# A change to a kernel

A Trainium2 kernel in raw Bass. Each change is traced through the code before it is run; then its result is given, and at the end why.

## The inputs

From the reference program:

~~~python
kernel_name = 'mk_seq_postln_d1_jaxref_r8_f2b1ae'
~~~

The reference program's inputs, by name, type and shape:

~~~text
L0_attn_hidden_states: float32 [2, 512, 512]
L0_attn_w_in: float32 [1284, 512]
L0_attn_conv_w: float32 [768, 4]
L0_attn_conv_b: float32 [768]
L0_attn_A_log: float32 [4]
L0_attn_D: float32 [4]
L0_attn_dt_bias: float32 [4]
L0_attn_w_out: float32 [512, 512]
L0_attn_ln1_w: float32 [512]
L0_attn_ln2_w: float32 [512]
L0_attn_gate_w: float32 [1792, 512]
L0_attn_up_w: float32 [1792, 512]
L0_attn_down_w: float32 [512, 1792]
L0_ffn_w_gate: float32 [1376, 512]
L0_ffn_w_up: float32 [1376, 512]
L0_ffn_w_down: float32 [512, 1376]
~~~

## The kernel

This version passes the check below. Parts that the changes do not touch are left out, as marked.

~~~python
from contextlib import ExitStack
import numpy as np
import concourse.bass as bass
from concourse import mybir
F32 = mybir.dt.float32
F32R = mybir.dt.float32r
BF16 = mybir.dt.bfloat16
ALU = mybir.AluOpType
ACT = mybir.ActivationFunctionType
P = 128
NB, L, D = 2, 512, 512
KD = D // P
NC = L // P
NT = NB * NC
H = 4
NX = 2 + H
NZ = H
TAPS = 4
FM = 1792 // P
I = 1376
FF = -(-I // P)
NIN = (NX + NZ) // 2
EPS = 1e-5
RAW = 2 * KD * P
MASKED = -3.0e38
DN_FIRST = 9
def build_schedule():
    steps, loads = [], []
    def load(kind, *which):
        loads.append((kind, *which))
        return ("load", len(loads) - 1)
    def scan_parts(b):
        parts = []
        for r in range(NC + 2):
            state = [("state", b, r - 1)] if 1 <= r <= NC else []
            enter = [("chunk", b, r)] if r < NC else []
            norm = [("norm2", b, r - 2)] if r >= 2 else []
            decay = [("decay", b, r)] if r < NC else []
            if r + 1 < NC:
                decay.append(("until", b, r + 1))
            leave = [("outproj", b, r - 1)] if 1 <= r <= NC else []
            turn = [("turn2", b, r - 2)] if r >= 2 else []
            parts += [([], state + enter, norm), (decay, turn + leave, [])]
        return parts
    steps += [("norm1", t) for t in range(NC)]
    steps += [("turn1", 0), ("turn1", 1), ("prepare",), ("turn1", 2), ("turn1", 3), load("in", 0)]
    steps += [("norm1", 4), ("norm1", 5), ("dt", 0), load("in", 1), ("norm1", 6), ("norm1", 7), ("dtturn", 0)]
    steps.append(load("in", 2))
    parts = scan_parts(0)
    for j in range(NX + NZ):
        before, after, last = parts.pop(0) if j >= NX + NZ - 2 else ([], [], [])
        steps += before + [("inproj", 0, j)]
        if j in (0, 2):
            steps.append(load("in", 3 + j // 2))
        if j == 4:
            steps.append(("until", 0, 0))
        if 3 <= j < 3 + NC:
            steps.append(("turn1", NC + j - 3))
        if j in (5, 6):
            steps.append(load("out", j - 5))
        if j == NX + NZ - 2:
            steps.append(("dt", 1))
        if j == NX + NZ - 1:
            steps.append(("dtturn", 1))
        steps += after + [("conv", 0, j)] + last
    sums = [("sumgu", f) for f in range(FF)] + [("sumdn", p) for p in range(FF // 2 + 1)]
    for j in range(NX + NZ):
        before, after, last = parts.pop(0)
        steps += before + [("inproj", 1, j)] + after + [("conv", 1, j)] + last
        if j % 2 == 1 and j < NX + NZ - 2:
            steps.append(load(*sums.pop(0)))
        if j >= NX + NZ - 2:
            steps.append(load("gu", 0, j - (NX + NZ - 2)))
        if j == NX:
            steps.append(("until", 1, 0))
    assert not parts
    parts = scan_parts(1)
    steps += sum(parts.pop(0), [])
    for f in range(FM):
        before, after, last = parts.pop(0) if parts else ([], [], [])
        steps.append(load("gu", 0, f + 2) if f + 2 < FM else load("dn", 0, f + 2 - FM))
        steps += before + [("gateup", 0, f)] + after + last
        if sums:
            steps.append(load(*sums.pop(0)))
        if f >= FM - 2:
            steps.append(("act", 0, f + 2 - FM))
    steps.append(("scales",))
    tern = [("qgu", f) for f in range(FF)] + [("qdn", p) for p in range(FF // 2 + 1)]
    for f in range(FM):
        if f % 2 == 0:
            p = f // 2 + 2
            steps.append(load("dn", 0, p) if p < FM // 2 else load("gu", 1, p - FM // 2))
        if f + 2 < FM:
            steps.append(("act", 0, f + 2))
        steps.append(("down", 0, f))
        if f % 2 == 1:
            steps.append(load(*tern.pop(0)))
    between = [("ln1", 0), ("ln1", 1), ("ln1x", 0), ("ln1", 2), ("ln1x", 1), ("ln1t", 0), ("ln1", 3), ("ln1x", 2),
               ("ln1t", 1), ("ln1x", 3), ("ln1t", 2), ("ln1t", 3)]
    for f in range(FM):
        steps.append(load("gu", 1, f + 2) if f + 2 < FM else load("dn", 1, f + 2 - FM))
        steps.append(("gateup", 1, f))
        if f == 0:
            steps += between[:4]
            between = between[4:]
        elif between:
            steps += between[:2]
            between = between[2:]
        if f >= FM - 2:
            steps.append(("act", 1, f + 2 - FM))
        if f % 2 == 1:
            steps.append(load(*tern.pop(0)))
    for f in range(FM):
        if f % 2 == 0 and f // 2 + 2 < FM // 2:
            steps.append(load("dn", 1, f // 2 + 2))
        if f + 2 < FM:
            steps.append(("act", 1, f + 2))
        steps.append(("down", 1, f))
        if f in (1, FM - 3, FM - 2):
            steps.append(load(*tern.pop(0)))
    between = [("ln1", 4), ("ln1", 5), ("ln1x", 4), ("ln1", 6), ("ln1x", 5), ("ln1t", 4), ("ln1", 7), ("ln1x", 6),
               ("ln1t", 5), ("ln1x", 7), ("ln1t", 6), ("ln1t", 7)]
    for b in range(NB):
# ... lines 124 to 138 left out
SCHEDULE, LOADS = build_schedule()
RAW_SLOTS = 3
WST_SLOTS = 3
ACT_SLOTS = 4
IN_ON_DVE = 2
INPROJ = [n for n, w in enumerate(LOADS) if w[0] == "in"]
SPLITS = [n for n, w in enumerate(LOADS) if w[0] in ("out", "gu", "dn")]
STREAMED = [n for n in SPLITS if LOADS[n][0] in ("gu", "dn")]
def psum_jobs():
    a, b = [], []
    for s in SCHEDULE:
        kind, at = s[0], s[1:]
        if kind == "dt":
            a.append(("dt", *at))
        elif kind == "inproj":
            a.append(("in", *at))
        elif kind == "gateup":
            a += [("g", *at), ("u", *at)]
        elif kind == "ffn":
            a += [("fg", *at), ("fu", *at)]
        elif kind in ("turn1", "ln1t", "scales", "dtturn"):
            b.append((kind, *at))
        elif kind == "chunk":
# ... lines 162 to 164 left out
        elif kind in ("outproj", "turn2", "ffndown"):
            b.append((kind, *at))
        elif kind == "down" and at[1] == 0:
            b += [("down", at[0], c) for c in range(NC)]
    return {j: n for n, j in enumerate(a)}, {j: n for n, j in enumerate(b)}
JOB_A, JOB_B = psum_jobs()
def layer_kernel(nc, hidden, w_in, w_dt, conv_w, conv_b, a_log, d_skip, dt_bias, w_out, ln1_w, ln2_w,
                 w_gu, w_dn, f_gu, f_dn, out):
    with ExitStack() as ctx:
        def sb(name, shape, dt=F32, scope=ctx):
            return scope.enter_context(nc.sbuf_tensor(name, shape, dt))
        def sem(name):
            return ctx.enter_context(nc.semaphore(name))
# ... lines 178 to 189 left out
        dtb_sb = sb("dtb_sb", [P, H])
        convw_sb = sb("convw_sb", [P, NX, TAPS])
        convb_sb = sb("convb_sb", [P, NX])
        minus_half = sb("minus_half", [P, 1])
        sq = sb("sq", [P, 2 * NT])
# ... lines 195 to 209 left out
        win_l = sb("win_l", [P, NIN, RAW], F32R, first)
        xbc0 = sb("xbc0", [P, NX, L], F32, first)
        sz0 = sb("sz0", [P, NZ, L], F32, first)
        first.close()
# ... lines 214 to 256 left out
        xbc, sz = (xbc0, xbc1), (sz0, sz1)
        psA = ctx.enter_context(nc.psum_tensor("psA", [P, 4, 512], F32))
        psB = ctx.enter_context(nc.psum_tensor("psB", [P, 4, 512], F32))
# ... lines 260 to 265 left out
        low_ready = sem("low_ready")
# ... lines 267 to 290 left out
        xbc_ready = sem("xbc_ready")
# ... lines 292 to 311 left out
        def bank_a(job):
            return psA[:, JOB_A[job] % 4, :]
        def bank_b(job):
            return psB[:, JOB_B[job] % 4, :]
        def freed_a(job):
            return a_free[JOB_A[job] % 4], JOB_A[job] // 4 + 1
        def freed_b(job):
            return b_free[JOB_B[job] % 4], JOB_B[job] // 4 + 1
        def heads(tile):
            return tile.rearrange("p (h q) -> p h q", h=H)
        def chunk(c):
            return slice(c * P, (c + 1) * P)
        def load_number(*load):
            return LOADS.index(load)
        def split_count(*load):
            return SPLITS.index(load_number(*load)) + 1
        def in_split(i):
            return (in_low_ready, i + 1) if i < IN_ON_DVE else (in_low_late, i + 1 - IN_ON_DVE)
        def ternary_down(f):
            return q_dn[:, f, :] if f < DN_FIRST else q_dn_end[:, f - DN_FIRST, :]
        def streamed(*load):
            return slot_parts(STREAMED.index(load_number(*load)) % WST_SLOTS)
        def slot_parts(slot):
            tile = wst[:, slot] if slot < WST_SLOTS - 1 else wst_end[:]
            return tile[:, 0, :], tile[:, 1, :]
        def raw_arrived(eng, n):
            eng.wait_ge(raw_loaded[n % RAW_SLOTS], 16 * (n // RAW_SLOTS + 1))
        def split_parts(n):
            kind, *at = LOADS[n]
            if kind == "in":
                return win_h[:, at[0], :], win_l[:, at[0], :]
            if kind == "out":
                return wout_h[:, at[0], :], wout_l[:, at[0], :]
            return slot_parts(STREAMED.index(n) % WST_SLOTS)
        def down_used(n):
            b, f = divmod(n, FM)
            if f == FM - 1:
                return b_done, JOB_B[("down", b, NC - 1)] + 1
            return act_free, (FM - 1) * b + f + 1
        def streamed_used(i):
            kind, b, f = LOADS[STREAMED[i]]
            return (a_done, JOB_A[("u", b, f)] + 1) if kind == "gu" else down_used(FM * b + 2 * f + 1)
        TERN = [n for n, w in enumerate(LOADS) if w[0] in ("qgu", "qdn")]
        SUMS = [n for n, w in enumerate(LOADS) if w[0] in ("sumgu", "sumdn")]
        TURNS = [s for s in SCHEDULE if s[0] in ("turn1", "turn2", "ln1t")]
        NORMS = [s for s in SCHEDULE if s[0] in ("norm1", "outproj", "ln1", "ln2")]
        N_CONST = 16 * 6
        def norm_number(step):
            return NORMS.index(step)
        def tile_of(step):
            return step[1] if len(step) == 2 else NC * step[1] + step[2]
        def raw_used(n):
            if n in SPLITS:
                return low_ready, SPLITS.index(n) + 1
            if n in INPROJ:
                return in_split(INPROJ.index(n))
            if n in TERN:
                return tern_ready, TERN.index(n) + 1
            return sum_ready, sum(sum_parts(m) for m in SUMS[:SUMS.index(n) + 1])
        def sum_parts(n):
            return 2 if LOADS[n][0] == "sumgu" else down_width(LOADS[n][1]) // D
        def down_width(p):
            return RAW if 2 * p + 1 < FF else D
# ... lines 375 to 377 left out
            def load_x(t):
                sp.dma_start(x[:, t, :], hidden[t]).then_inc(x_loaded[t], 16)
# ... lines 380 to 409 left out
        def _(pool):
            chain = [0]
            def link(ins):
                chain[0] += 1
                ins.then_inc(pool_chain, 1)
                pool.wait_ge(pool_chain, chain[0])
            def reciprocal_deviation(step, mean_square, factor):
                i = norm_number(step)
                link(nc.gpsimd.tensor_scalar(var[:, i:i + 1], mean_square, factor, EPS, ALU.mult, ALU.add))
                nc.gpsimd.tensor_tensor(rstd[:, i:i + 1], var[:, i:i + 1], minus_half[:], ALU.pow)\
                    .then_inc(rstd_ready, 1)
# ... lines 421 to 437 left out
            def prepare():
                pool.wait_ge(consts_loaded, N_CONST)
                pool.wait_ge(wdt_ready, 2)
                nc.gpsimd.tensor_tensor(wdt[:, :, H:2 * H], wdt_raw[:], wdt[:, :, 0:H].bitcast(F32), ALU.subtract)\
                    .then_inc(wdt_ready, 1)
                nc.gpsimd.tensor_tensor(heads(diag_d[:]), ident[:].bitcast(F32).unsqueeze(1).to_broadcast([P, H, P]),
                                        dskip_sb[:].unsqueeze(2).to_broadcast([P, H, P]), ALU.mult)\
                    .then_inc(diag_ready, 1)
            def low_part_of_input(n):
                high, low = split_parts(n)
                pool.wait_ge(in_high_ready, INPROJ.index(n) + 1)
                raw_arrived(pool, n)
                nc.gpsimd.tensor_tensor(low, raw[:, n % RAW_SLOTS, :], high.bitcast(F32), ALU.subtract)\
                    .then_inc(in_low_late, 1)
            def up_to_query(t):
                b, c = t // NC, t % NC
                pool.wait_ge(dt_ready, b + 1)
                if t >= 1:
                    last = ((t - 1) // NC, (t - 1) % NC)
                    pool.wait_ge(b_done, JOB_B[("csb" if last[1] > 0 else "seg", *last)] + 1)
                for to, part in ((until_h, adt_h), (until_l, adt_l)):
                    nc.gpsimd.tensor_tensor(
                        heads(to[:]), tri[:].unsqueeze(1).to_broadcast([P, H, P]),
                        part[:, b, H * c:H * c + H].bitcast(F32).unsqueeze(2).to_broadcast([P, H, P]),
                        ALU.mult).then_inc(until_ready, 1)
            for step in SCHEDULE:
                kind, at = step[0], step[1:]
                if kind == "load" and at[0] in SPLITS:
                    n = at[0]
                    high, low = split_parts(n)
                    pool.wait_ge(high_ready, SPLITS.index(n) + 1)
                    raw_arrived(pool, n)
                    if n in STREAMED and STREAMED.index(n) >= WST_SLOTS:
                        pool.wait_ge(*streamed_used(STREAMED.index(n) - WST_SLOTS))
                    nc.gpsimd.tensor_tensor(low, raw[:, n % RAW_SLOTS, :], high.bitcast(F32), ALU.subtract)\
                        .then_inc(low_ready, 1)
                elif kind == "norm1":
                    pool.wait_ge(sq_ready, at[0] + 1)
                    reciprocal_deviation(step, sq[:, at[0]:at[0] + 1], 1.0 / D)
                elif kind == "prepare":
                    prepare()
                elif kind == "load" and at[0] in INPROJ[IN_ON_DVE:]:
                    low_part_of_input(at[0])
                elif kind == "until":
                    up_to_query(tile_of(step))
                elif kind == "decay":
                    b, c = at
                    t = NC * b + c
                    if c < NC - 1:
# ... lines 487 to 489 left out
                        if i >= 1:
                            before = (b, c - 1) if c else (b - 1, NC - 2)
                            pool.wait_ge(b_done, JOB_B[("st", *before)] + 1)
                        nc.gpsimd.tensor_tensor(heads(xs[:]), xnbn[:, 0:P].unsqueeze(1).to_broadcast([P, H, P]),
                                                wend[:, t % 2, :].unsqueeze(2).to_broadcast([P, H, P]), ALU.mult)\
                            .then_inc(xs_ready, 1)
                    if c > 0:
                        i = (NC - 1) * b + c - 1
                        pool.wait_ge(*freed_b(("csb", b, c)))
                        pool.wait_ge(xbc_ready, NX * (b + 1))
                        nc.gpsimd.tensor_tensor(heads(ecs[:]), heads(ecs[:]), xbc[b][:, 2:NX, chunk(c)], ALU.mult)\
                            .then_inc(cs_scaled, 1)
                    pool.wait_ge(*freed_b(("cb", b, c)))
                    pool.wait_ge(diag_ready, 1)
                    nc.gpsimd.tensor_tensor(decay[:], decay[:], diag_d[:], ALU.add).then_inc(att_ready, 1)
                elif kind == "outproj":
                    t = tile_of(step)
                    i = NT + t
                    pool.wait_ge(sq_ready, i + 1)
                    reciprocal_deviation(step, sq[:, i:i + 1], 1.0 / D)
                    pool.wait_ge(*freed_b(step))
                    nc.gpsimd.tensor_tensor(x[:, t, :], x[:, t, :], nrm[:, t % 2, :], ALU.add).then_inc(u_ready, 1)
                elif kind in ("ln1", "ln2"):
                    t = tile_of(step)
                    i = t if kind == "ln1" else NT + t
                    pool.wait_ge(bn_ready, i + 1)
                    reciprocal_deviation(step, mv[:, i, 1:2], 1.0)
                elif kind == "inter":
                    b, f = at
                    n = FF * b + f
                    pool.wait_ge(inth_ready, n + 1)
                    pool.wait_ge(*freed_a(("fu", b, f)))
                    nc.gpsimd.tensor_tensor(int_l[:, f, :], prod_t[:, n % 2, :], int_h[:, f, :].bitcast(F32),
                                            ALU.subtract).then_inc(int_ready, 1)
        @block.scalar
        def _(s):
            def prepare():
                s.wait_ge(consts_loaded, N_CONST)
                s.wait_ge(wdt_ready, 1)
                nc.scalar.activation(wdt[:, :, 0:H], wdt_raw[:], ACT.Copy).then_inc(wdt_ready, 1)
                nc.scalar.activation(aneg[:], alog_sb[:], ACT.Exp).then_inc(aexp_ready, 1)
            def conv_silu(b, j):
                s.wait_ge(*freed_a(("in", b, j)))
                nc.scalar.activation(xbc[b][:, j, :], xbc[b][:, j, :], ACT.Silu).then_inc(xbc_ready, 1)
            sums = 0
            for step in SCHEDULE:
                kind, at = step[0], step[1:]
                if kind == "load" and at[0] in INPROJ + SPLITS:
                    n = at[0]
                    high, _ = split_parts(n)
                    raw_arrived(s, n)
                    if n in STREAMED and STREAMED.index(n) >= WST_SLOTS:
                        s.wait_ge(*streamed_used(STREAMED.index(n) - WST_SLOTS))
                    nc.scalar.activation(high, raw[:, n % RAW_SLOTS, :], ACT.Copy)\
                        .then_inc(in_high_ready if n in INPROJ else high_ready, 1)
                elif kind == "load" and LOADS[at[0]][0] in ("sumgu", "sumdn"):
                    n = at[0]
                    what, f = LOADS[n]
                    raw_arrived(s, n)
                    if what == "sumgu":
                        parts = [(slice(0, RAW // 2), f), (slice(RAW // 2, RAW), FF + f)]
                    else:
                        wide = down_width(f)
                        parts = [(slice(k, k + D), None) for k in range(0, wide, D)]
                    for cols, col in parts:
                        if col is None:
                            col = 2 * FF + sums
                            sums += 1
                        nc.scalar.activation(raw[:, n % RAW_SLOTS, cols], raw[:, n % RAW_SLOTS, cols], ACT.Abs,
                                             accum_out=absum[:, col:col + 1]).then_inc(sum_ready, 1)
                elif kind == "norm1":
                    t = at[0]
                    s.wait_ge(x_loaded[t], 16)
                    nc.scalar.activation(xn[:, t, :], x[:, t, :], ACT.Square, accum_out=sq[:, t:t + 1])\
                        .then_inc(sq_ready, 1)
                elif kind == "prepare":
                    prepare()
                elif kind in ("turn1", "turn2", "ln1t"):
                    t = tile_of(step)
                    s.wait_ge(b_done, JOB_B[step] + 1)
                    nc.scalar.activation(xT_h[:, :, chunk(t)], bank_b(step).rearrange("p (k q) -> p k q", k=KD),
                                         ACT.Copy).then_inc(xTh_ready, 1)
                elif kind == "dt":
                    b = at[0]
                    s.wait_ge(a_done, JOB_A[("dt", b)] + 1)
                    nc.scalar.activation(nrm[0:2 * H, b, :], bank_a(("dt", b))[0:2 * H, :], ACT.Copy)\
                        .then_inc(freed_a(("dt", b))[0], 1)
                elif kind == "dtturn":
                    b = at[0]
                    s.wait_ge(dte_in, b + 1)
                    nc.scalar.activation(dtw[:, 2, :], dtw[:, 1, :], ACT.Exp).then_inc(dte_out, 1)
                    s.wait_ge(dtl_in, b + 1)
                    nc.scalar.activation(dtw[:, 4, :], dtw[:, 3, :], ACT.Ln).then_inc(dtl_out, 1)
                elif kind == "inproj":
                    b, j = at
                    job = ("in", b, j)
                    s.wait_ge(a_done, JOB_A[job] + 1)
                    if j < NX:
                        nc.scalar.activation(xbc[b][:, j, :], bank_a(job), ACT.Identity, bias=convb_sb[:, j:j + 1],
                                             scale=convw_sb[:, j, TAPS - 1:TAPS]).then_inc(conv_begun, 1)
                    else:
                        sem_free, _ = freed_a(job)
                        nc.scalar.activation(sz[b][:, j - NX, :], bank_a(job), ACT.Silu).then_inc(sem_free, 1)
                    if 1 <= j <= NX:
                        conv_silu(b, j - 1)
                elif kind == "chunk":
                    b, c = at
                    t = NC * b + c
                    s.wait_ge(b_done, JOB_B[("xb", b, c)] + 1)
                    if t >= 1:
                        s.wait_ge(b_done, JOB_B[("y", (t - 1) // NC, (t - 1) % NC)] + 1)
                    nc.scalar.activation(xnbn[:], bank_b(("xb", b, c))[:, 0:2 * P], ACT.Copy)\
                        .then_inc(freed_b(("xb", b, c))[0], 1)
                    s.wait_ge(b_done, JOB_B[("seg", b, c)] + 1)
                    nc.scalar.activation(decay[:], bank_b(("seg", b, c)), ACT.Exp)\
                        .then_inc(freed_b(("seg", b, c))[0], 1)
                    if c > 0:
                        job = ("csb", b, c)
                        s.wait_ge(b_done, JOB_B[job] + 1)
                        nc.scalar.activation(gend[:, t % 2, :], heads(bank_b(job))[:, :, P - 1], ACT.Exp)\
                            .then_inc(gend_ready, 1)
                        s.wait_ge(gend_ready, (NC - 1) * b + c)
                        nc.scalar.activation(ecs[:], bank_b(job), ACT.Exp).then_inc(freed_b(job)[0], 1)
                elif kind == "state":
                    t = tile_of(step)
                    s.wait_ge(*freed_b(("y", *at)))
                    if t >= 1:
                        s.wait_ge(sq_ready, NT + t)
                    nc.scalar.activation(yt_h[:], yt[:], ACT.Copy).then_inc(yth_done, 1)
                elif kind == "outproj":
                    t = tile_of(step)
                    s.wait_ge(*freed_b(step))
                    nc.scalar.activation(yt_h[:], nrm[:, t % 2, :], ACT.Square,
                                         accum_out=sq[:, NT + t:NT + t + 1]).then_inc(sq_ready, 1)
                elif kind == "gateup":
                    b, f = at
                    n = FM * b + f
                    job = ("g", b, f)
                    s.wait_ge(a_done, JOB_A[job] + 1)
                    if n >= 2:
                        s.wait_ge(*freed_a(("u", (n - 2) // FM, (n - 2) % FM)))
                    nc.scalar.activation(silu_t[:, n % 2, :], bank_a(job), ACT.Silu).then_inc(freed_a(job)[0], 1)
                elif kind == "act":
                    b, f = at
                    n = FM * b + f
                    s.wait_ge(*freed_a(("u", b, f)))
                    if n >= ACT_SLOTS:
                        s.wait_ge(*down_used(n - ACT_SLOTS))
                    nc.scalar.activation(act_hl[:, n % ACT_SLOTS, 0, :], act[:, f, :], ACT.Copy).then_inc(acth_ready, 1)
                elif kind == "ffn":
# ... lines 640 to 645 left out
                    if n >= 2:
                        s.wait_ge(*freed_a(("fu", (n - 2) // FF, (n - 2) % FF)))
                    nc.scalar.activation(gate_t[:, n % 2, :], bank_a(job), ACT.Copy).then_inc(freed_a(job)[0], 1)
                elif kind == "inter":
                    b, f = at
                    n = FF * b + f
                    s.wait_ge(*freed_a(("fu", b, f)))
                    nc.scalar.activation(int_h[:, f, :], prod_t[:, n % 2, :], ACT.Copy).then_inc(inth_ready, 1)
        @block.vector
        def _(v):
            chain = [0]
            def link(ins):
                chain[0] += 1
                ins.then_inc(dve_chain, 1)
                v.wait_ge(dve_chain, chain[0])
            def turned(step):
                n = TURNS.index(step)
                t = tile_of(step)
                v.wait_ge(xTh_ready, n + 1)
                nc.vector.tensor_tensor(xT_l[:, :, chunk(t)], bank_b(step).rearrange("p (k q) -> p k q", k=KD),
                                        xT_h[:, :, chunk(t)].bitcast(F32), ALU.subtract)\
                    .then_inc(freed_b(step)[0], 1)
            def statistics(t, i):
                link(nc.vector.bn_stats(bn6[:, i % 2, :], x[:, t, :]))
                nc.vector.bn_aggr(mv[:, i, :], bn6[:, i % 2, :]).then_inc(bn_ready, 1)
            for step in SCHEDULE:
                kind, at = step[0], step[1:]
                if kind == "norm1":
                    t = at[0]
                    v.wait_ge(rstd_ready, norm_number(step) + 1)
# ... lines 676 to 678 left out
                    nc.vector.scalar_tensor_tensor(out=xn[:, t, :], in0=x[:, t, :],
                                                   scalar=rstd[:, norm_number(step):norm_number(step) + 1],
                                                   in1=ln1_sb[:], op0=ALU.mult, op1=ALU.mult).then_inc(nrm_ready, 1)
                elif kind in ("turn1", "turn2", "ln1t"):
                    turned(step)
                elif kind == "load" and at[0] in INPROJ[:IN_ON_DVE]:
                    n = at[0]
                    high, low = split_parts(n)
                    v.wait_ge(in_high_ready, INPROJ.index(n) + 1)
                    raw_arrived(v, n)
                    nc.vector.tensor_tensor(low, raw[:, n % RAW_SLOTS, :], high.bitcast(F32), ALU.subtract)\
                        .then_inc(in_low_ready, 1)
                elif kind == "dtturn":
                    b = at[0]
                    v.wait_ge(b_done, JOB_B[step] + 1)
                    v.wait_ge(aexp_ready, 1)
                    by_chunk = "p (c h) -> p c h"
                    chunks_heads = [P, NC, H]
                    parts = bank_b(step)[:, 0:2 * NC * H].rearrange("p (c a h) -> p c a h", a=2, h=H)
                    before_bias = dtw[:, 7, :].rearrange(by_chunk, h=H)
                    link(nc.vector.tensor_tensor(before_bias, parts[:, :, 0, :],
# ... lines 700 to 722 left out
                elif kind == "conv" and at[1] < NX:
# ... lines 724 to 727 left out
                    for back in range(1, TAPS):
# ... lines 729 to 732 left out
                        if back < TAPS - 1:
                            link(add)
                    add.then_inc(freed_a(job)[0], 1)
                elif kind == "decay":
                    b, c = at
# ... lines 738 to 754 left out
                elif kind == "state":
                    b, c = at
                    t = NC * b + c
                    if c < NC - 1:
# ... lines 759 to 762 left out
                        else:
                            v.wait_ge(gend_ready, (NC - 1) * b + c)
                            v.wait_ge(*freed_b(("st", b, c - 1)))
                            for h in range(H):
                                last = nc.vector.scalar_tensor_tensor(
                                    out=state[:, c % 2, chunk(h)], in0=state[:, (c - 1) % 2, chunk(h)],
                                    scalar=gend[:, t % 2, h:h + 1], in1=bank_b(job_s)[:, chunk(h)],
                                    op0=ALU.mult, op1=ALU.add)
                        last.then_inc(freed_b(job_s)[0], 1)
                    job = ("y", b, c)
                    v.wait_ge(b_done, JOB_B[job] + 1)
                    v.wait_ge(*freed_a(("in", b, NX + NZ - 1)))
                    if t >= 1:
                        v.wait_ge(yth_done, t)
# ... lines 777 to 780 left out
                elif kind == "outproj":
                    t = tile_of(step)
                    v.wait_ge(b_done, JOB_B[step] + 1)
                    before = ("dtturn", t) if t < 2 else ("turn2", (t - 2) // NC, (t - 2) % NC)
                    v.wait_ge(b_done, JOB_B[before] + 1)
                    nc.vector.tensor_tensor(nrm[:, t % 2, :], bank_b(step), x[:, t, :], ALU.add)\
                        .then_inc(freed_b(step)[0], 1)
# ... lines 788 to 796 left out
                elif kind == "gateup":
                    b, f = at
                    v.wait_ge(*freed_a(("g", b, f)))
                    job = ("u", b, f)
                    v.wait_ge(a_done, JOB_A[job] + 1)
                    nc.vector.tensor_tensor(act[:, f, :], silu_t[:, (FM * b + f) % 2, :], bank_a(job), ALU.mult)\
                        .then_inc(freed_a(job)[0], 1)
                elif kind == "act":
                    b, f = at
# ... lines 806 to 825 left out
                elif kind == "load" and LOADS[at[0]][0] in ("qgu", "qdn"):
# ... lines 827 to 831 left out
                    if what == "qdn" and 2 * f + 1 >= DN_FIRST:
                        v.wait_ge(actl_ready, NB * FM)
                    if what == "qgu":
                        parts = [(slice(0, RAW // 2), 0, q_gu[:, f, 0:RAW // 2]),
# ... lines 836 to 841 left out
                    for i, (cols, w, to) in enumerate(parts):
# ... lines 843 to 845 left out
                        if i < len(parts) - 1:
                            link(last)
                    last.then_inc(tern_ready, 1)
                elif kind == "ln1":
                    t = at[0]
                    job = ("down", t // NC, t % NC)
                    v.wait_ge(b_done, JOB_B[job] + 1)
                    v.wait_ge(u_ready, t + 1)
                    nc.vector.tensor_tensor(x[:, t, :], bank_b(job), x[:, t, :], ALU.add).then_inc(freed_b(job)[0], 1)
                    v.wait_ge(*freed_b(job))
                    statistics(t, t)
# ... lines 857 to 862 left out
                elif kind == "ffn":
                    b, f = at
                    n = FF * b + f
                    v.wait_ge(*freed_a(("fg", b, f)))
                    job = ("fu", b, f)
                    v.wait_ge(a_done, JOB_A[job] + 1)
                    if n >= 2:
                        v.wait_ge(int_ready, n - 1)
                    nc.vector.tensor_tensor(prod_t[:, n % 2, :], gate_t[:, n % 2, :], bank_a(job), ALU.mult)\
                        .then_inc(freed_a(job)[0], 1)
                elif kind == "ffndown":
                    t = tile_of(step)
# ... lines 875 to 888 left out
        def _(pe):
            def open_a(job):
                if JOB_A[job] >= 4:
                    pe.wait_ge(a_free[JOB_A[job] % 4], JOB_A[job] // 4)
                return bank_a(job)
            def open_b(job):
                if JOB_B[job] >= 4:
                    pe.wait_ge(b_free[JOB_B[job] % 4], JOB_B[job] // 4)
                return bank_b(job)
            def split_product(ps, parts, low_weights):
                for i, (sh, _, mh, ml) in enumerate(parts):
                    nc.tensor.matmul(ps, sh, mh, start=i == 0, stop=False)
                    nc.tensor.matmul(ps, sh, ml, start=False, stop=False)
                if low_weights:
                    pe.wait_ge(*low_weights)
                for i, (_, sl, mh, _) in enumerate(parts):
                    done = nc.tensor.matmul(ps, sl, mh, start=False, stop=i == len(parts) - 1)
                return done
            def turn(step, tile):
                ps = open_b(step)
                for k in range(KD):
                    done = nc.tensor.transpose(ps[:, chunk(k)], tile[:, chunk(k)], ident[:].bitcast(F32))
                done.then_inc(b_done, 1)
            def seq(tile, k, b):
                return tile[:, k, b * L:(b + 1) * L]
            pe.wait_ge(consts_ready, 1)
            for step in SCHEDULE:
                kind, at = step[0], step[1:]
                if kind == "turn1":
                    pe.wait_ge(nrm_ready, at[0] + 1)
                    turn(step, xn[:, at[0], :])
# ... lines 920 to 923 left out
                elif kind == "ln1t":
                    pe.wait_ge(ln1_ready, at[0] + 1)
                    turn(step, x[:, at[0], :])
                elif kind == "dt":
                    b = at[0]
                    for c in range(NC):
                        pe.wait_ge(*freed_b(("turn1", NC * b + c)))
                    pe.wait_ge(wdt_ready, 3)
                    ps = open_a(("dt", b))
                    for k in range(KD):
                        nc.tensor.matmul(ps, wdt[:, k, :], seq(xT_h, k, b), start=k == 0, stop=False)
                        done = nc.tensor.matmul(ps, wdt[:, k, :], seq(xT_l, k, b), start=False, stop=k == KD - 1)
                    done.then_inc(a_done, 1)
                elif kind == "dtturn":
                    b = at[0]
                    pe.wait_ge(*freed_a(("dt", b)))
                    ps = open_b(step)
                    for c in range(NC):
                        done = nc.tensor.transpose(ps[:, 2 * H * c:2 * H * (c + 1)], nrm[0:2 * H, b, chunk(c)],
                                                   ident[0:2 * H, 0:2 * H].bitcast(F32))
                    done.then_inc(b_done, 1)
                elif kind == "inproj":
                    b, j = at
                    for c in range(NC if j == 0 else 0):
                        pe.wait_ge(*freed_b(("turn1", NC * b + c)))
                    pe.wait_ge(in_high_ready, j // 2 + 1)
                    ps = open_a(("in", b, j))
                    cols = [slice(2 * P * k + P * (j % 2), 2 * P * k + P * (j % 2) + P) for k in range(KD)]
                    split_product(ps, [(win_h[:, j // 2, cols[k]], win_l[:, j // 2, cols[k]], seq(xT_h, k, b),
                                        seq(xT_l, k, b)) for k in range(KD)], in_split(j // 2)).then_inc(a_done, 1)
                elif kind == "chunk":
                    b, c = at
                    pe.wait_ge(xbc_ready, NX * (b + 1))
                    ps = open_b(("xb", b, c))
                    nc.tensor.transpose(ps[:, 0:P], xbc[b][:, 0, chunk(c)], ident[:].bitcast(F32))
                    nc.tensor.transpose(ps[:, P:2 * P], xbc[b][:, 1, chunk(c)], ident[:].bitcast(F32)).then_inc(b_done, 1)
                    ps = open_b(("cb", b, c))
                    nc.tensor.matmul(heads(ps), xbc[b][:, 1, chunk(c)], xbc[b][:, 2:NX, chunk(c)], start=True,
                                     stop=True).then_inc(b_done, 1)
                    pe.wait_ge(until_ready, 2 * (NC * b + c + 1))
                    ps = open_b(("seg", b, c))
                    nc.tensor.matmul(ps, strict[:], until_h[:], start=True, stop=False)
                    nc.tensor.matmul(ps, strict[:], until_l[:], start=False, stop=False)
                    nc.tensor.matmul(heads(ps), ident[:], maskneg[:].unsqueeze(1).to_broadcast([P, H, P]), start=False,
                                     stop=True).then_inc(b_done, 1)
                    if c > 0:
                        ps = open_b(("csb", b, c))
                        nc.tensor.matmul(ps, ones[:].to_broadcast([P, P]), until_h[:], start=True, stop=False)
                        nc.tensor.matmul(ps, ones[:].to_broadcast([P, P]), until_l[:], start=False, stop=True)\
                            .then_inc(b_done, 1)
                elif kind == "state":
# ... lines 975 to 977 left out
                    if c < NC - 1:
                        pe.wait_ge(xs_ready, (NC - 1) * b + c + 1)
                        ps = open_b(("st", b, c))
                        nc.tensor.matmul(ps, xnbn[:, P:2 * P], xs[:], start=True, stop=True).then_inc(b_done, 1)
                    ps = open_b(("y", b, c))
                    if c > 0:
                        pe.wait_ge(*freed_b(("st", b, c - 1)))
                        pe.wait_ge(cs_scaled, (NC - 1) * b + c)
                        for h in range(H):
                            nc.tensor.matmul(ps[:, chunk(h)], state[:, (c - 1) % 2, chunk(h)],
                                             ecs[:, chunk(h)], start=h == 0, stop=False)
                    pe.wait_ge(att_ready, t + 1)
                    done = nc.tensor.matmul(ps, xnbn[:, 0:P], decay[:], start=c == 0, stop=True)
                    done.then_inc(b_done, 1)
                elif kind == "outproj":
                    t = tile_of(step)
                    pe.wait_ge(y_ready, t + 1)
                    pe.wait_ge(low_ready, split_count("out", 1))
                    ps = open_b(step)
                    w = [slice(D * (h % 2), D * (h % 2) + D) for h in range(H)]
                    split_product(ps, [(yt_h[:, chunk(h)], yt_l[:, chunk(h)], wout_h[:, h // 2, w[h]],
                                        wout_l[:, h // 2, w[h]]) for h in range(H)], None).then_inc(b_done, 1)
                elif kind == "gateup":
                    b, f = at
                    pe.wait_ge(high_ready, split_count("gu", b, f))
                    for c in range(NC):
                        pe.wait_ge(*freed_b(("turn2", b, c)))
                    high, low = streamed("gu", b, f)
                    for half, job in enumerate((("g", b, f), ("u", b, f))):
                        ps = open_a(job)
                        cols = [slice((half * KD + k) * P, (half * KD + k + 1) * P) for k in range(KD)]
                        done = split_product(ps, [(high[:, cols[k]], low[:, cols[k]], seq(xT_h, k, b),
                                                   seq(xT_l, k, b)) for k in range(KD)],
                                             (low_ready, split_count("gu", b, f)) if half == 0 else None)
                        done.then_inc(a_done, 1)
                elif kind == "down":
                    b, f = at
                    n = FM * b + f
                    pe.wait_ge(high_ready, split_count("dn", b, f // 2))
                    pe.wait_ge(actl_ready, n + 1)
                    high, low = streamed("dn", b, f // 2)
                    cols = slice(D * (f % 2), D * (f % 2) + D)
                    act_high = [act_hl[:, n % ACT_SLOTS, 0, chunk(c)] for c in range(NC)]
                    act_low = [act_hl[:, n % ACT_SLOTS, 1, chunk(c)] for c in range(NC)]
                    for c in range(NC):
                        ps = open_b(("down", b, c)) if f == 0 else bank_b(("down", b, c))
                        nc.tensor.matmul(ps, act_high[c], high[:, cols], start=f == 0, stop=False)
                        nc.tensor.matmul(ps, act_low[c], high[:, cols], start=False, stop=False)
                    pe.wait_ge(low_ready, split_count("dn", b, f // 2))
                    for c in range(NC):
                        done = nc.tensor.matmul(bank_b(("down", b, c)), act_high[c], low[:, cols], start=False,
                                                stop=f == FM - 1)
                        if f == FM - 1:
                            done.then_inc(b_done, 1)
                        elif c == NC - 1:
                            done.then_inc(act_free, 1)
                elif kind == "scales":
                    pe.wait_ge(*raw_used(SUMS[-1]))
                    ps = open_b(step)
                    nc.tensor.matmul(ps[:, 0:3 * FF], ones[:].bitcast(F32).to_broadcast([P, P]), absum[:, 0:3 * FF], start=True, stop=True)\
                        .then_inc(b_done, 1)
                elif kind == "ffn":
                    b, f = at
                    pe.wait_ge(tern_ready, [LOADS[n] for n in TERN].index(("qgu", f)) + 1)
                    for c in range(NC):
                        pe.wait_ge(*freed_b(("ln1t", NC * b + c)))
                    for half, job in enumerate((("fg", b, f), ("fu", b, f))):
                        ps = open_a(job)
                        for k in range(KD):
                            w = q_gu[:, f, (half * KD + k) * P:(half * KD + k + 1) * P]
                            nc.tensor.matmul(ps, w, seq(xT_h, k, b), start=k == 0, stop=False)
                            done = nc.tensor.matmul(ps, w, seq(xT_l, k, b), start=False, stop=k == KD - 1)
                        done.then_inc(a_done, 1)
                elif kind == "ffndown":
                    b, c = at
                    ps = open_b(step)
                    pe.wait_ge(tern_ready, len(TERN))
                    for f in range(FF):
                        pe.wait_ge(int_ready, FF * b + f + 1)
                        nc.tensor.matmul(ps, int_h[:, f, chunk(c)], ternary_down(f), start=f == 0, stop=False)
                        done = nc.tensor.matmul(ps, int_l[:, f, chunk(c)], ternary_down(f), start=False,
                                                stop=f == FF - 1)
                    done.then_inc(b_done, 1)
def _columns(w, per):
    n_out, n_in = w.shape
    a = w.reshape(n_out // (per * P), per * P, n_in // P, P)
    return np.ascontiguousarray(a.transpose(0, 3, 2, 1)).reshape(n_out // (per * P), P, -1)
def _gate_up(gate, up):
    return np.ascontiguousarray(np.concatenate([_columns(gate, 1), _columns(up, 1)], axis=2))
def _down(w):
    n_out, n_in = w.shape
    a = w.T.reshape(n_in // (2 * P), 2, P, n_out)
    return np.ascontiguousarray(a.transpose(0, 2, 1, 3)).reshape(n_in // (2 * P), P, 2 * n_out)
def kernel(**inputs):
# ... lines 1072 to 1074 left out
    w_in = a["w_in"]
    order = np.concatenate([w_in[D:D + NX * P], w_in[0:D]])
    w_dt = w_in[D + NX * P:].T.reshape(KD, P, H).transpose(1, 0, 2).reshape(P, KD * H)
    def padded(w, axis, tiles):
        pad = [(0, 0), (0, 0)]
        pad[axis] = (0, tiles * P - w.shape[axis])
        return np.pad(w, pad)
    arrays = {
        "hidden": a["hidden_states"].reshape(NT, P, D),
        "w_in_t": _columns(order, 2),
        "w_dt": np.ascontiguousarray(w_dt),
        "conv_w": np.ascontiguousarray(a["conv_w"].reshape(NX, P, TAPS).transpose(1, 0, 2)),
        "conv_b": np.ascontiguousarray(a["conv_b"].reshape(NX, P).T),
        "a_log": a["A_log"].reshape(1, H),
        "d_skip": a["D"].reshape(1, H),
# ... lines 1090 to 1098 left out
    arrays = {k: np.ascontiguousarray(v) for k, v in arrays.items()}
    nc = bacc.Bacc("TRN2", target_bir_lowering=False, num_devices=1)
    args = [nc.dram_tensor(f"in_{k}", v.shape, mybir.dt.from_np(v.dtype), kind="ExternalInput").ap()
            for k, v in arrays.items()]
    out = nc.dram_tensor("out", (NT, P, D), F32, kind="ExternalOutput").ap()
# ... lines 1104 to 1107 left out
~~~

## The check

Each version is built for the chip and then run in the instruction-level simulator with its race detector on. The run must end, and the outputs must be finite and agree with the reference within bounds. A version can fail by a data race, a semaphore race, a deadlock, NaN or inf, wrong values, a read of memory that it has not written, or a refusal by the build. The simulator fills memory that was never written with NaN and refuses most reads of bytes that still belong to an earlier tile.

## Change 1, to the kernel above

~~~diff
--- before.py
+++ after.py
@@ -44,18 +44,20 @@
         return parts
     steps += [("norm1", t) for t in range(NC)]
     steps += [("turn1", 0), ("turn1", 1), ("prepare",), ("turn1", 2), ("turn1", 3), load("in", 0)]
-    steps += [("norm1", 4), ("norm1", 5), ("dt", 0), load("in", 1), ("norm1", 6), ("norm1", 7), ("dtturn", 0)]
+    steps += [("norm1", 4), ("norm1", 5), ("dt", 0), load("in", 1), ("norm1", 6), ("norm1", 7)]
     steps.append(load("in", 2))
     parts = scan_parts(0)
     for j in range(NX + NZ):
         before, after, last = parts.pop(0) if j >= NX + NZ - 2 else ([], [], [])
         steps += before + [("inproj", 0, j)]
+        if j == 0:
+            steps.append(("dtturn", 0))
         if j in (0, 2):
             steps.append(load("in", 3 + j // 2))
         if j == 4:
             steps.append(("until", 0, 0))
-        if 3 <= j < 3 + NC:
-            steps.append(("turn1", NC + j - 3))
+        if 1 <= j <= NC:
+            steps.append(("turn1", NC + j - 1))
         if j in (5, 6):
             steps.append(load("out", j - 5))
         if j == NX + NZ - 2:
@@ -66,8 +68,10 @@
     sums = [("sumgu", f) for f in range(FF)] + [("sumdn", p) for p in range(FF // 2 + 1)]
     for j in range(NX + NZ):
         before, after, last = parts.pop(0)
-        steps += before + [("inproj", 1, j)] + after + [("conv", 1, j)] + last
-        if j % 2 == 1 and j < NX + NZ - 2:
+        steps += before + [("inproj", 1, j)] + after + last
+        if j % 2 == 1:
+            steps += [("conv", 1, j - 1), ("conv", 1, j)]
+        if j % 2 == 1 and j < NX + NZ - 2 or j == 0:
             steps.append(load(*sums.pop(0)))
         if j >= NX + NZ - 2:
             steps.append(load("gu", 0, j - (NX + NZ - 2)))
@@ -78,13 +82,14 @@
     steps += sum(parts.pop(0), [])
     for f in range(FM):
         before, after, last = parts.pop(0) if parts else ([], [], [])
+        if f == FM - 1:
+            steps.append(("scales",))
         steps.append(load("gu", 0, f + 2) if f + 2 < FM else load("dn", 0, f + 2 - FM))
         steps += before + [("gateup", 0, f)] + after + last
         if sums:
             steps.append(load(*sums.pop(0)))
         if f >= FM - 2:
             steps.append(("act", 0, f + 2 - FM))
-    steps.append(("scales",))
     tern = [("qgu", f) for f in range(FF)] + [("qdn", p) for p in range(FF // 2 + 1)]
     for f in range(FM):
         if f % 2 == 0:
@@ -1022,11 +1027,10 @@
                     for c in range(NC):
                         ps = open_b(("down", b, c)) if f == 0 else bank_b(("down", b, c))
                         nc.tensor.matmul(ps, act_high[c], high[:, cols], start=f == 0, stop=False)
-                        nc.tensor.matmul(ps, act_low[c], high[:, cols], start=False, stop=False)
-                    pe.wait_ge(low_ready, split_count("dn", b, f // 2))
-                    for c in range(NC):
-                        done = nc.tensor.matmul(bank_b(("down", b, c)), act_high[c], low[:, cols], start=False,
-                                                stop=f == FM - 1)
+                        if c == 0:
+                            pe.wait_ge(low_ready, split_count("dn", b, f // 2))
+                        nc.tensor.matmul(ps, act_high[c], low[:, cols], start=False, stop=False)
+                        done = nc.tensor.matmul(ps, act_low[c], high[:, cols], start=False, stop=f == FM - 1)
                         if f == FM - 1:
                             done.then_inc(b_done, 1)
                         elif c == NC - 1:
~~~

### Trace

1. The hunks, in order.
- (a) `("dtturn", 0)` moves from before `load("in", 2)` to just after `("inproj", 0, 0)`. It touches a psB job, `nrm`, `dtw`, `dte_*`, `dtl_*`.
- (b) `turn1` 4..7 move from j = 3..6 to j = 1..4 of batch 0. They touch psB jobs, `xT_h`, `xT_l`, `xTh_ready`.
- (c) In batch 1, `("conv", 1, j)` is emitted in pairs after odd j. It touches psA frees, `xbc[1]`, `conv_begun`.
- (d) One more sum load comes after j = 0. It touches `raw` slots, `sum_ready`, `absum`.
- (e) `scales` moves before the step of `gateup` 0, 13. It touches a psB job.
- (f) In `down`, the second loop over c is merged into the first. It touches the psB banks, `low_ready`, `act_free`, `b_done`.

2. Hunk (a). Constants: NX = 6, NZ = 4, NC = 4. Does moving `dtturn` make Act and DVE wait on each other? DVE's `dtturn` needs `b_done` from PE, and PE's needs `freed_a(("dt", 0))`, which Act increments at `("dt", 0)`, earlier. Act at `("inproj", 0, 0)` has no `conv_silu`, since `1 <= j <= NX` is false at j = 0, so it goes on to `dtturn` and serves `dte_out`. DVE then reaches `conv` 0, 0 before Act needs it in `inproj` 0, 1. The first reader shown of the dt results is `until` 0, 0 on Pool, at j = 4, with `pool.wait_ge(dt_ready, b + 1)`. This closes.

3. Hunk (b). At j = 1 the order is inproj(0,1), turn1(4), conv(0,1). Act in inproj(0,1) runs `conv_silu(0, 0)`, which waits for DVE conv(0,0), placed in j = 0, ahead of turn1(4). For j = 2 the wait is for conv(0,1), ahead of turn1(5). The same holds for j = 3 and 4. PE's `pe.wait_ge(nrm_ready, at[0] + 1)` needs 5..8, produced by norm1 steps before the loop. `open_b` and `freed_b` both derive from `psum_jobs`, so the banks follow the new order. `turn1(4)` writes columns of batch 1 in `xT_h`, which batch 0's matmuls do not read. No fault.

4. Hunk (c): the new order must be written out against `scan_parts(0)`. It holds 2 parts per r for r = 0..5, 12 in all. Batch 0 takes parts 0 and 1 at j = 8, 9. Batch 1 takes part j + 2 at j.
- j = 0, part 2 (r = 1): inproj(1,0), state(0,0), chunk(0,1), load sum.
- j = 1, part 3: decay(0,1), until(0,2), inproj(1,1), outproj(0,0), conv(1,0), conv(1,1), load sum.
- j = 2, part 4 (r = 2): inproj(1,2), state(0,1), chunk(0,2), norm2(0,0).
- j = 3, part 5: decay(0,2), until(0,3), inproj(1,3), turn2(0,0), outproj(0,1), conv(1,2), conv(1,3), load sum.

5. At j = 1, does Act block? Act in inproj(1,1) executes `s.wait_ge(*freed_a(("in", 1, 0)))`, which needs DVE conv(1,0). Ahead of it DVE has only outproj(0,0) in the moved span. Its printed waits are `b_done` for outproj(0,0) and for ("dtturn", 0), both increments of PE. PE's outproj needs `y_ready`, whose source lies in unprinted lines, but the state step that makes y stands at j = 0, ahead of inproj(1,1) on every engine. On the printed lines nothing there depends on Act's later steps, so j = 1 gets through.

6. At j = 2, Act's `conv_silu(1, 1)` waits for conv(1,1), which DVE ran in j = 1. It gets through. DVE then has state(0,1) and norm2(0,0). The latter's body is unprinted, but its Act input would be the Square of outproj(0,0), already past on Act.

7. At j = 3, Act and DVE are put side by side. Act, in program order: inproj(1,3), which is the Identity activation and then `conv_silu(1, 2)`, because `1 <= j <= NX`; then turn2(0,0); then outproj(0,1). DVE: decay(0,2), turn2(0,0), outproj(0,1), conv(1,2), conv(1,3).
Act's wait: `s.wait_ge(*freed_a(("in", b, j)))` with (1, 2). JOB_A is dt0 = 0, in(0,0..8) = 1..9, dt1 = 10, in(0,9) = 11, in(1,0) = 12, in(1,1) = 13, in(1,2) = 14. So bank 2 must reach 14 // 4 + 1 = 4. Jobs 2, 6, 10 give 3. The fourth comes from `add.then_inc(freed_a(job)[0], 1)` in DVE's conv(1,2). The next job of that bank, 18, is in(1,6), which comes later.
DVE's wait before conv(1,2): `turned(step)` for turn2(0,0) does `v.wait_ge(xTh_ready, n + 1)`. TURNS has the eight `turn1` first, so n = 8 and the value is 9. The printed increment of `xTh_ready` is Act's activation in the `("turn1", "turn2", "ln1t")` branch, one per turn step. Eight have run, and the ninth is Act's turn2(0,0), after inproj(1,3) in Act's stream.

8. Could this cycle be broken? Each engine's stream is issued in program order and the waits sit in that stream, so Act cannot reach turn2(0,0) while blocked in `conv_silu(1, 2)`. DVE cannot reach conv(1,2) while blocked in `turned`. Before the change conv(1,2) stood in j = 2, ahead of turn2(0,0), so Act's wait was met. Now Act waits for DVE conv(1,2), DVE waits for Act turn2(0,0), and no timing changes that. The unprinted conv lines cannot move the branch ahead of turn2 in the loop over SCHEDULE.

9. Hunk (d). There are 11 + 6 = 17 sums. Batch 1 now pops at j = 0, 1, 3, 5, 7, which is 5, and 12 remain. The condition parses as (odd and j < 8) or j == 0. Load numbers follow append order, so slot use `n % 3` and `raw_used` stay consistent on the printed lines.

10. Hunk (e). The 12 remaining sums are popped at f = 0..11, so `scales` ahead of f = 13 comes after `SUMS[-1]`, and PE's `raw_used(SUMS[-1])` can be met by Act's earlier steps. Its psB index is ordered after every turn2 of batch 1 (parts end at f = 10) and before the down jobs. No fault seen; the reader is unprinted.

11. Hunk (f). For each c the products are high·high, high·low, low·high in one bank. `start` is only on the first at f = 0, and `stop` only on the last at f = 13. The wait on `low_ready` comes at c = 0, before any `low` read. `act_free` is incremented on the last matmul of c = 3, and the Trainium skill's page on TensorE states that matmuls complete in program order, so earlier reads of the slot are covered. The same three products are summed.

12. Weighing: hunks (a), (b), (d), (e) and (f) close on the printed lines. The pairing of conv makes a certain wait cycle between the Scalar and Vector streams at j = 3 of batch 1, early in the run and on every schedule. No earlier race or wrong read was found. The forecast is that the run stops there with no output.

Verdict before the run: it deadlocks (chance of passing: 3 in 100).

### Result

The version deadlocked.

~~~text
DeadlockException: Deadlock detected!
simulate(): machine quiescent with 27 timeline(s) still parked — deadlock:
  core 0 I-1671: parked on SemWait { wait: SyncWait { sync_type: semaphore, id: 137, ant_name: Some("xTh_ready"), wait_mode: sem_ge_imm, wait_value: Some(9), wait_reg: None }, receive_overhead_ns: 7 }
  core 0 I-2813: parked on SemWait { wait: SyncWait { sync_type: semaphore, id: 132, ant_name: Some("b_free2"), wait_mode: sem_ge_imm, wait_value: Some(7), wait_reg: None }, receive_overhead_ns: 29 }
  core 0 I-368: parked on SemWait { wait: SyncWait { sync_type: semaphore, id: 134, ant_name: Some("sq_ready"), wait_mode: sem_ge_imm, wait_value: Some(10), wait_reg: None }, receive_overhead_ns: 35 }
  core 0 I-903: parked on SemWait { wait: SyncWait { sync_type: semaphore, id: 128, ant_name: Some("a_free2"), wait_mode: sem_ge_imm, wait_value: Some(4), wait_reg: None }, receive_overhead_ns: 8 }
[cut]
~~~

## Trying a fix

Step 7 found this. `xTh_ready` at 9 is Vector's wait for turn2(0,0), `a_free2` at 4 is Scalar's for conv(1,2), and `sq_ready` at 10 is Pool's for outproj(0,1), stuck behind them. The message is cut. The pair must precede `after`, on which Scalar's later steps depend.

~~~diff
--- before.py
+++ after.py
@@ -69,7 +69,6 @@
     for j in range(NX + NZ):
         before, after, last = parts.pop(0)
-        steps += before + [("inproj", 1, j)] + after + last
-        if j % 2 == 1:
-            steps += [("conv", 1, j - 1), ("conv", 1, j)]
+        pair = [("conv", 1, j - 1), ("conv", 1, j)] if j % 2 == 1 else []
+        steps += before + [("inproj", 1, j)] + pair + after + last
         if j % 2 == 1 and j < NX + NZ - 2 or j == 0:
             steps.append(load(*sums.pop(0)))
~~~

At every odd j, Vector now runs conv(1,j-1) before `turned`, so Scalar's `conv_silu` returns and Scalar reaches turn2. conv(1,j) needs Scalar's Identity activation of inproj(1,j), which stands ahead of that `conv_silu`. Both convolutions stay paired. The psA banks are freed before inproj(1,j+4) needs them. What remains is a fault in left-out lines, or one in the other hunks that the deadlock hid; neither looks likely. Chance of passing: 88 in 100.

The patched version passed the check.

The run confirms that the cycle is gone and no other fault shows; the patched version was not run on a chip. The patch cures the fault and keeps the pairs. Two wordings are too wide: "every odd j" holds for 1, 3 and 5, as Vector skips conv from `NX`; and "must precede" binds only conv(1,j-1), only where `after` holds a turn2, and only while `conv_silu` stays inside Scalar's inproj step. The need comes from Vector's turn2 in `after`, which waits for Scalar's turn2, a step behind the blocked `conv_silu`. Conv(1,j) could stay behind `after`, an order given up here.

## Why change 1 failed

The deciding rule comes from the code: two in-order streams, each with a wait that only a later step of the other can meet. Before the change conv(1, 2) came in j = 2, ahead of turn2(0, 0), which protected the Act wait. On a chip the two streams would hang too: the Trainium skill's page on debugging hangs names unsatisfiable semaphore waits as a cause, and its PSUM page calls the ScalarE and VectorE queues strict FIFO.

The trace in hindsight. The forecast was right, by the real cause. Steps 7 and 8 decided it, and their counts and the old place of conv(1, 2) hold. One statement in step 5 is false: outproj(0, 0) is not the only Vector step that conv(1, 0) now follows. By step 4's own list decay(0, 1) now also stands ahead of it, with a Vector body that is left out; the run got past it, so the forecast is not affected. The result settles the doubts of steps 5 and 6 about j = 1 and 2: the Act wait that parked is the one for job 14, so the waits for jobs 12 and 13 had been met. Steps 5 and 6 rested partly on left-out y and norm2 lines, and step 10 on an unprinted reader of the scales. Hunks (a), (b), (d), (e) and (f), closed by the trace, are untouched by the repair and stand in the patched version, which passed as a whole; no run tested one of them alone.

To carry over. When a schedule change delays one engine's step, find every wait for its increment on another engine, including waits issued inside a different step kind, and check that no step now ahead of the delayed one waits, directly or through a third engine, for something that the blocked engine does only after that wait.
